# A change to a kernel

A Trainium2 kernel in raw Bass. Each change is traced through the code before it is run; then its result is given, and at the end why.

## The inputs

The reference program's inputs, by name, type and shape:

~~~text
L0_attn_resid: float32 [4, 1024, 256]
L0_attn_norm_w: float32 [256]
L0_attn_skip_w: float32 [512, 256]
L0_attn_in_w: float32 [512, 256]
L0_attn_conv_w: float32 [512, 4]
L0_attn_conv_b: float32 [512]
L0_attn_wd1: float32 [128, 512]
L0_attn_wd2: float32 [512, 128]
L0_attn_wd2_b: float32 [512]
L0_attn_wB: float32 [16, 512]
L0_attn_wC: float32 [16, 512]
L0_attn_A_log: float32 [512, 16]
L0_attn_W_D: float32 [512]
L0_attn_out_w: float32 [256, 512]
L0_ffn_Wr: float32 [256, 8]
L0_ffn_W1: float32 [8, 256, 512]
L0_ffn_V1: float32 [8, 256, 512]
L0_ffn_W2: float32 [8, 512, 256]
~~~

## The kernel

This version passes the check below. Parts that the changes do not touch are left out, as marked.

~~~python
import concourse.bass as bass
from concourse import mybir
from contextlib import ExitStack
F32 = mybir.dt.float32
I32 = mybir.dt.int32
ALU = mybir.AluOpType
ACT = mybir.ActivationFunctionType
AX = mybir.AxisListType
P = 128
BATCH, SEQ, D = 4, 1024, 256
E, N, R, TAPS = 512, 16, 128, 4
EXPERTS, FF, TOPK = 8, 512, 2
EPS = 1e-5
TOKENS = BATCH * SEQ
KD, KE = D // P, E // P
CH = 256
SUB = CH // P
CHUNKS = TOKENS // CH
CPB = SEQ // CH
TT = TOKENS // P
JT = TOKENS * TOPK // P + EXPERTS
GROUPS = ((0, SUB), (SUB, TT))
STAT_VAR, STAT_RMS, STAT_LN = (1, 19), (9, 27), (18, 36)
STAT_LOGITS, STAT_MASK, STAT_END = 39, 58, 76
# ... lines 25 to 36 stand in the diff
    1: [2, 2, 5, 10, 17],
    14: [2, 2, 4, 11, 16],
    15: [2, 2, 5, 9, 13],
    "other": [2, 2, 4, 11, 13],
}
F_PLACES = {
    0: [1, 3, 4, 6, 8, 9, 11, 13, 13, 15, 16, 17, 20, 21, 21, 23, 25, 27],
    1: [1, 4, 6, 6, 9, 12, 13, 14, 16, 17, 19, 20, 21, 23, 24, 25, 31],
    14: [1, 5, 8, 10, 10, 13, 13, 14, 16, 16, 19, 20, 21, 22, 23, 25, 26, 28],
    15: [1, 4, 8, 9, 15, 16, 18, 21, 23, 24, 25, 26, 27, 29],
    "other": [0, 1, 7, 8, 10, 11, 13, 14, 15, 16, 20, 21, 22, 22, 24, 27, 28, 31],
}
# ... lines 49 to 58 stand in the diff
def pieces(c):
    at = [[] for _ in range(2 * N)]
    def put(table, kinds, chunk):
        for place, kind in zip(table.get(c, table["other"]), kinds):
            at[place].append((kind + (chunk,)) if len(kind) > 1 else (kind[0], 0, chunk))
    if c >= 1:
        put(O_PLACES, O_PIECES, c - 1)
    if c + 1 < CHUNKS:
        put(B_PLACES, B_PIECES, c + 1)
    places = F_PLACES.get(c, F_PLACES["other"])
    if c == 0:
        work = [("R", i) for i in range(TT // 2 + 2)]
    elif c == 1:
        work = [("D", i) for i in range(TT // 2)] + [("FB", -1)]
    elif c < LAST_FFN:
        first = TPC * (c - FIRST_FFN)
        work = [(kind, first + k) for k in range(TPC) for kind in ("FA", "FB", "FC")]
    elif c == LAST_FFN:
        work = [("FA", JT), ("FC", JT)] + [("S", t) for t in range(len(places) - 2)]
    else:
        work = [("S", t) for t in range(TT - SUB - len(places), TT - SUB)]
    assert len(work) == len(places)
    for place, piece in zip(places, work):
        at[place].append(piece)
    if c == CHUNKS - 1:
        for q, place in enumerate(LAST_GATE):
            at[place].append(("O2", q, c))
    if c == 0:
        for place, kind in zip(RA_PLACES, ("RA", "RC", "RD", "RP", "RB", "RE")):
            at[place].append((kind,))
    return at
def prologue():
# ... lines 91 to 101 stand in the diff
def ahead(t):
    return [0, 1] if t == 0 else [t + 1] if t < TT - SUB else []
def banks_of(piece):
    kind = piece[0]
    if kind == "B2":
        return ["G"] if piece[1] == 0 else ["V"]
    if kind == "O3":
        return ["H"] if piece[1] == 0 else ["V"]
    if kind == "FA":
        return (["H"] if piece[1] < JT else []) + (["G"] if piece[1] > 0 else [])
    if kind == "FB":
        return (["V"] if piece[1] >= 0 else []) + (["X"] if piece[1] + 1 < JT else [])
    if kind == "FC":
# ... lines 115 to 121 stand in the diff
    begins = {}
    uses, count = {}, {"H": 0, "V": 0, "X": 0, "G": 0}
    def walk(piece):
        for b in banks_of(piece):
            uses[b, piece] = count[b]
            count[b] += 1
    for piece in order:
# ... lines 129 to 131 left out
        for place in pieces(c):
            for piece in place:
                walk(piece)
    for piece in epilogue():
        walk(piece)
    return uses, begins
def mamba_moe(nc, x, norm_w, skip_wT, in_wT, conv_w, conv_b, wd1T, wd2T, wd2_b, wBCT, A_log, W_D, out_wT,
              Wr, W1, V1, W2, ident, tri, cst, out):
    USES, BEGINS = count_uses()
    ctx = ExitStack()
    with ctx:
        def sb(name, shape, dt=F32):
            return ctx.enter_context(nc.sbuf_tensor(name, shape, dt))
        def sem(name):
            return ctx.enter_context(nc.semaphore(name))
# ... lines 147 to 152 stand in the diff
        v1 = sb("v1", [P, EXPERTS * WE])
        w2 = sb("w2", [P, EXPERTS * WE])
        inw = sb("inw", [P, KD, E])
        skw = sb("skw", [P, KD, E])
        wd1 = sb("wd1", [P, KE, R])
        wd2 = sb("wd2", [P, E])
        wbc = sb("wbc", [P, KE, 2 * N])
        outw = sb("outw", [P, KE, D])
# ... lines 161 to 167 left out
        idn = sb("idn", [P, P])
# ... lines 169 to 183 left out
        xch = sb("xch", [P, 2, SUB, D])
        rnT = sb("rnT", [P, 2, KD, CH])
        xin = sb("xin", [P, KE, TAPS - 1 + CH])
        xc = sb("xc", [P, KE, CH])
        tap = sb("tap", [P, 2, CH])
        tqB = sb("tqB", [P, 2, CH])
# ... lines 190 to 203 stand in the diff
        th = sb("th", [P, FF])
        g1 = sb("g1", [P, FF])
# ... lines 206 to 217 stand in the diff
        ld_small = sem("ld_small")
        ld_late = sem("ld_late")
        ld_x = [sem(f"ld_x{i}") for i in range(4)]
        bst = sem("bst")
# ... lines 222 to 230 left out
        full = {b: sem("full_" + b) for b in "HVXG"}
        free = {b: sem("free_" + b) for b in "HVXG"}
# ... lines 233 to 238 left out
        x2r = sem("x2r")
        dtr = sem("dtr")
        spx = sem("spx")
        dlt = sem("dlt")
        uu = sem("uu")
        tqo = sem("tqo")
# ... lines 245 to 252 stand in the diff
        s_hT = sem("s_hT")
        s_acc = sem("s_acc")
        xn_r = sem("xn_r")
# ... lines 256 to 270 left out
        def at_least(eng, s, value):
            if value > 0:
                eng.wait_ge(s, value)
        def wait_full(eng, b, piece):
            at_least(eng, full[b], USES[b, piece] + 1)
        def wait_free(eng, b, piece):
            at_least(eng, free[b], USES[b, piece])
        def wait_taken(eng, b, piece):
            at_least(eng, free[b], USES[b, piece] + 1)
        def gate_place(q, c):
            return tqB[:, :, :] if q == 1 and c == CHUNKS - 1 else tqO[:, :, :]
        def add_delta(eng, ops, c):
            eng.wait_ge(spx, 6 * c + 6)
            wait_taken(eng, "V", ("B4", 0, c))
            ops.tensor_tensor(delta[:, c % 2, :, :], delta[:, c % 2, :, :], y1[:, :, :], ALU.add).then_inc(dlt, 1)
# ... lines 286 to 292 stand in the diff
            ops.tensor_tensor(y1[:, 2 * q:2 * q + 2, :], y1[:, 2 * q:2 * q + 2, :], gate_place(q, c),
                              ALU.mult).then_inc(gate, 1)
        FIRST_LOADS, SMALL_LOADS, LATE_LOADS = 5, 7, 5
# ... lines 296 to 298 left out
        def _(sp):
            def load_quarter(t):
                sp.dma_start(xall[:, t:t + 8, :], x_rows[t * P:(t + 8) * P, :].rearrange("(t p) d -> p t d", p=P)).then_inc(ld_x[t // 8], 16)
            def load_chunk(c):
                if c >= 2:
                    wait_full(sp, "G", ("B1", 0, c - 2))
                sp.dma_start(xch[:, c % 2, :, :], x_rows[c * CH:(c + 1) * CH, :].rearrange("(s p) d -> p s d", p=P)).then_inc(ld_xch[c % 2], 16)
            def load_tile(j):
                if j >= 2:
                    wait_full(sp, "X", ("FB", j - 3))
                sp.dma_start(tok[:, j % 2, :], xbuf[j * P:(j + 1) * P, :]).then_inc(ld_xs[j % 2], 16)
            def load_sum(t):
                i = t % 2
                at_least(sp, o_out[i], 16 * (t // 2))
                sp.dma_start(sbuf_x[i], x_rows[t * P:(t + 1) * P, :]).then_inc(ld_s[i], 16)
# ... lines 314 to 323 stand in the diff
                    t = SUB * c + s
                    if c < CHUNKS - 1:
                        sp.dma_start(mbuf[t * P:(t + 1) * P, :], mst[:, s, :]).then_inc(m_out[s], 16)
                elif kind == "R" and piece[1] < 8:
                    sp.wait_ge(zero_set, 2)
                    a0, a1 = piece[1] * JT // 8, (piece[1] + 1) * JT // 8
                    sp.dma_start(xbuf.rearrange("(p a) d -> p a d", p=P)[:, a0:a1, :],
                                 gT[:, 0:D].unsqueeze(1).to_broadcast([P, a1 - a0, D])).then_inc(zeroed, 16)
                elif kind == "D" and piece[1] == TT // 2 - 1:
                    sp.wait_ge(xn_r, 2 * TT)
                    sp.dma_start(w1[:, :].rearrange("p (e k f) -> p e k f", e=EXPERTS, k=KD), W1.rearrange("e (k p) f -> p e k f", p=P)).then_inc(ld_w, 16)
                elif kind == "RE":
                    sp.wait_ge(stat, STAT_END)
                    sp.dma_start(v1[:, :].rearrange("p (e k f) -> p e k f", e=EXPERTS, k=KD), V1.rearrange("e (k p) f -> p e k f", p=P)).then_inc(ld_w, 16)
                    sp.dma_start(w2[:, :].rearrange("p (e k f) -> p e k f", e=EXPERTS, k=FF // P), W2.rearrange("e (k p) f -> p e k f", p=P)).then_inc(ld_w, 16)
                elif kind == "FB" and piece[1] == -1:
                    for i in range(RING):
                        sp.wait_ge(disp[i], 16 * 2 * TT // RING)
                    load_tile(0)
                    load_tile(1)
                elif kind == "FA" and piece[1] + 2 < JT:
                    load_tile(piece[1] + 2)
                elif kind == "FC" and piece[1] > 0:
                    j = piece[1] - 1
                    wait_taken(sp, "X", piece)
                    sp.dma_start(ybuf[j * P:(j + 1) * P, :], tok[:, 2 + j % 2, :]).then_inc(y_out[j % 2], 16)
                elif kind == "LD":
                    load_sum(TT - 1)
                elif kind == "S":
                    t = piece[1]
                    if t == 0:
                        for k in range(2):
                            sp.wait_ge(y_out[k], 16 * JT // 2)
                    for tn in ahead(t):
                        load_sum(tn)
                    sp.wait_ge(sums, 3 * (t + 1))
                    sp.dma_start(out_rows[t * P:(t + 1) * P, :], sbuf_m[t % 2]).then_inc(o_out[t % 2], 16)
# ... lines 361 to 369 left out
            ):
                for dst, src in loads:
                    sp.dma_start(dst, src).then_inc(done, 16)
            for t in range(0, TT, 8):
                load_quarter(t)
            for dst, src in [(wrt[:, :, :], Wr.rearrange("(k p) e -> p k e", p=P)),
                             (outw[:, :, :], out_wT.rearrange("(k p) d -> p k d", p=P)),
                             (skw[:, :, :], skip_wT.rearrange("(k p) e -> p k e", p=P)),
                             (trim, tri), (csts, cst)]:
                sp.dma_start(dst, src).then_inc(ld_late, 16)
# ... lines 380 to 388 stand in the diff
                sp.wait_ge(o_out[i], 16 * TT // 2)
                sp.wait_ge(m_out[i], 16 * (CHUNKS - 1))
                sp.wait_ge(y_out[i], 16 * JT // 2)
        @block.scalar
        def _(act):
            act.dma_start(idn[:, :], ident).then_inc(ld_first, 16)
# ... lines 395 to 402 left out
            act.wait_ge(ld_first, 16 * FIRST_LOADS)
            def exps(u):
                c, n = divmod(u, N)
# ... lines 406 to 420 stand in the diff
                    c = piece[2]
                    act.wait_ge(ld_xch[c % 2], 16 * (c // 2 + 1))
                    for s in range(SUB):
                        t = SUB * c + s
                        nc.scalar.activation(xch[:, c % 2, s, :], xch[:, c % 2, s, :], ACT.Identity,
                                             bias=nm2[:, t:t + 1], scale=s2[:, t:t + 1]).then_inc(z_done, 1)
                    wait_full(act, "G", piece)
                    if c >= 2:
                        wait_full(act, "G", ("O2", 1, c - 2))
                    for k in range(KD):
                        ins = nc.scalar.activation(rnT[:, c % 2, k, :], bank["G"][:, k * CH:(k + 1) * CH], ACT.Identity,
                                                   scale=nw[:, k:k + 1])
                    ins.then_inc(free["G"], 1)
                elif kind == "B2":
# ... lines 435 to 437 left out
                    if q == 0:
# ... lines 439 to 442 left out
                        else:
                            src = xin[:, :, CH:CH + TAPS - 1]
                        nc.scalar.activation(xin[:, :, 0:TAPS - 1], src, ACT.Copy).then_inc(halo, 1)
                    act.wait_ge(halo, c + 1)
                    wait_full(act, b, piece)
                    nc.scalar.activation(xin[:, 2 * q:2 * q + 2, TAPS - 1:], bank[b][:, :].rearrange("p (k t) -> p k t", k=2),
                                         ACT.Copy).then_inc(free[b], 1)
                elif kind == "X2":
# ... lines 451 to 464 stand in the diff
                                         ACT.Copy).then_inc(free["G"], 1)
                elif kind == "B4":
                    c = piece[2]
                    if c >= 1:
                        at_least(act, dlt, c)
                    if c >= 2:
                        wait_full(act, "V", ("O3", 1, c - 2))
                        act.wait_ge(uu, c - 1)
                    for q, b in enumerate("HV"):
                        wait_full(act, b, piece)
                        for i in range(2):
# ... lines 476 to 478 left out
                            ins = nc.scalar.activation(delta[:, c % 2, e, :], bank[b][:, i * CH:(i + 1) * CH], ACT.Relu,
                                                       bias=db[:, e:e + 1])
                        ins.then_inc(free[b], 1)
                elif kind == "SP":
                    c = piece[2]
                    act.wait_ge(spx, 6 * c + 4)
                    nc.scalar.activation(y1[:, :, :], y1[:, :, :], ACT.Exp, scale=-1.0).then_inc(spx, 1)
                    act.wait_ge(spx, 6 * c + 5)
# ... lines 487 to 497 stand in the diff
                    if c < CHUNKS - 1:
                        at_least(act, gate, 2 * c + q)
# ... lines 500 to 505 stand in the diff
                    s, c = piece[1], piece[2]
                    b = "HV"[s]
                    t = SUB * c + s
                    wait_full(act, b, piece)
                    at_least(act, m_out[s], 16 * c)
                    nc.scalar.activation(mst[:, s, :], bank[b][:, 0:D], ACT.Identity, bias=nmr[:, t:t + 1]).then_inc(free[b], 1)
                elif kind == "R":
                    i = piece[1]
                    if i < TT // 2:
                        if i >= 2:
                            wait_full(act, "V", ("R", i - 1))
                        for t in (2 * i, 2 * i + 1):
                            nc.scalar.activation(tok[:, t % 4, :], xall[:, t, :], ACT.Identity, bias=nmr[:, t:t + 1],
                                                 scale=rstd[:, t:t + 1]).then_inc(xn_r, 1)
                    if 1 <= i <= TT // 2:
                        for k, t in enumerate((2 * i - 2, 2 * i - 1)):
                            wait_full(act, "HV"[k], piece)
                            at_least(act, lgt, t - 1)
                            nc.scalar.activation(xT[:, k, :, :], bank["HV"[k]][:, 0:D].rearrange("p (k t) -> p k t", k=KD),
                                                 ACT.Copy).then_inc(free["HV"[k]], 1)
# ... lines 526 to 528 left out
                elif kind == "D":
                    for t in (2 * piece[1], 2 * piece[1] + 1):
# ... lines 531 to 534 left out
                        nc.scalar.activation(ring[t % RING], xall[:, t, :], ACT.Identity, bias=nmr[:, t:t + 1],
                                             scale=rstd[:, t:t + 1]).then_inc(xn_r, 1)
# ... lines 537 to 546 left out
                elif kind == "FB":
                    j = piece[1]
                    if j + 1 < JT:
# ... lines 550 to 552 left out
                        nc.scalar.activation(xT[:, (j + 1) % 2, :, :], bank["X"][:, 0:D].rearrange("p (k t) -> p k t", k=KD),
                                             ACT.Copy).then_inc(free["X"], 1)
                    if j >= 0:
                        wait_full(act, "V", piece)
                        nc.scalar.activation(vs[:, :], bank["V"][:, :], ACT.Copy).then_inc(free["V"], 1)
                elif kind == "FC" and piece[1] > 0:
# ... lines 559 to 564 left out
                    nc.scalar.activation(tok[:, 2 + j % 2, :], bank["X"][:, 0:D], ACT.Copy).then_inc(free["X"], 1)
            for piece in prologue():
                if piece == ("X2", 0, 0):
                    act.wait_ge(ld_small, 16 * SMALL_LOADS)
                    nc.scalar.activation(Am[:, :, :], Am[:, :, :], ACT.Exp).then_inc(aprep, 1)
                if piece == ("ST",):
                    roots(1)
                do(piece)
            act.wait_ge(wprep, 5)
            exps(0)
# ... lines 575 to 583 stand in the diff
        @block.gpsimd
        def _(pool):
            nc.gpsimd.memset(gT[:, :], 0.0).then_inc(zero_set, 1)
            nc.gpsimd.memset(edge[:, :, :], 0.0).then_inc(zero_set, 1)
            pool.wait_ge(ld_small, 16 * SMALL_LOADS)
            for w, k in ((wd1[:, :, :], 0.5), (wbc[:, :, 0:N], 0.25), (wbc[:, :, N:2 * N], 0.5), (WD[:, :], 0.5)):
                nc.gpsimd.tensor_scalar(w, w, k, 1.0, ALU.mult, ALU.mult).then_inc(wprep, 1)
            pool.wait_ge(aprep, 1)
# ... lines 592 to 603 stand in the diff
                    nc.gpsimd.indirect_dma_start(
                        out=gbuf[t % 2][:, k * D:(k + 1) * D], out_offset=None, in_=ybuf,
                        in_offset=bass.IndirectOffsetOnAxis(ap=sl[:, t:t + 1], axis=0)).then_inc(gat[t % 2], 16)
            def do(piece):
                kind = piece[0]
                if kind == "R" and piece[1] == 2:
                    pool.wait_ge(ld_late, 16 * LATE_LOADS)
                    nc.gpsimd.tensor_scalar(outw[:, :, :], outw[:, :, :], 0.5, 1.0, ALU.mult, ALU.mult).then_inc(wprep, 1)
                elif kind == "CV" and piece[2] not in DVE_CONV:
                    e, c = piece[1], piece[2]
# ... lines 614 to 620 stand in the diff
                                                       ALU.mult, ALU.mult if w else ALU.add)
                    product(xc[:, e, :], 0, cb[:, e:e + 1]).then_inc(cvs, 1)
                    product(tap[:, 0, :], 1, 1.0).then_inc(cvs, 1)
                    product(tap[:, 1, :], 2, 1.0).then_inc(cvs, 1)
                    pool.wait_ge(cvs, first + 3)
                    nc.gpsimd.tensor_tensor(xc[:, e, :], xc[:, e, :], tap[:, 0, :], ALU.add).then_inc(cvs, 1)
                    pool.wait_ge(cvs, first + 4)
                    product(tap[:, 0, :], 3, 1.0).then_inc(cvs, 1)
                    nc.gpsimd.tensor_tensor(xc[:, e, :], xc[:, e, :], tap[:, 1, :], ALU.add).then_inc(cvs, 1)
                    pool.wait_ge(cvs, first + 6)
                    nc.gpsimd.tensor_tensor(xc[:, e, :], xc[:, e, :], tap[:, 0, :], ALU.add).then_inc(conv, 1)
                    pool.wait_ge(conv, KE * c + e + 1)
# ... lines 633 to 668 left out
            for c in range(CHUNKS):
                at = pieces(c)
                for n in range(N):
# ... lines 672 to 674 left out
                    for piece in at[2 * n]:
                        do(piece)
                    pool.wait_ge(s_scan, 4 * u + 4)
                    nc.gpsimd.tensor_copy(carry[:, n, :], hb[:, u % 2, :, CH - 1]).then_inc(s_cc, 1)
                    for piece in at[2 * n + 1]:
                        do(piece)
            for piece in epilogue():
                do(piece)
# ... lines 683 to 699 stand in the diff
                    at_least(pe, s_acc, 2 * (u - 1) + s + 1)
                    for e in range(KE):
                        mm = pe.transpose(hps[s][:, e * P:(e + 1) * P], hb[:, u % 2, e, s * P:(s + 1) * P], idn[:, :])
                    mm.then_inc(s_hT, 1)
            def do(piece):
                kind = piece[0]
                if kind == "B1":
                    c = piece[2]
                    wait_free(pe, "G", piece)
                    for s in range(SUB):
                        pe.wait_ge(z_done, SUB * c + s + 1)
                        for k in range(KD):
                            mm = pe.transpose(bank["G"][:, k * CH + s * P:k * CH + (s + 1) * P],
                                              xch[:, c % 2, s, k * P:(k + 1) * P], idn[:, :])
                    mm.then_inc(full["G"], 1)
                elif kind == "B2" or kind == "O2":
# ... lines 716 to 719 left out
                    wait_taken(pe, "G", ("B1", 0, c))
                    for i in range(2):
                        e = 2 * q + i
                        for k in range(KD):
                            mm = pe.matmul(bank[b][:, i * CH:(i + 1) * CH], w[:, k, e * P:(e + 1) * P],
                                           rnT[:, c % 2, k, :], start=(k == 0), stop=(k == KD - 1))
                    mm.then_inc(full[b], 1)
                elif kind == "B3":
                    c = piece[2]
                    wait_free(pe, "G", piece)
                    pe.wait_ge(x2r, 2 * c + 2)
# ... lines 731 to 734 left out
                    for s in range(SUB):
                        for k in range(KE):
                            mm = pe.matmul(bank["G"][:, CH + s * 2 * N:CH + (s + 1) * 2 * N], x2[:, c % 2, k, s * P:(s + 1) * P],
                                           wbc[:, k, :], start=(k == 0), stop=(k == KE - 1))
                    mm.then_inc(full["G"], 1)
                elif kind == "B4":
                    c = piece[2]
                    wait_taken(pe, "G", ("B3", 0, c))
                    for q, b in enumerate("HV"):
                        wait_free(pe, b, piece)
                        for i in range(2):
                            e = 2 * q + i
                            mm = pe.matmul(bank[b][:, i * CH:(i + 1) * CH], wd2[:, e * P:(e + 1) * P], dtT[:, :],
                                           start=True, stop=True)
# ... lines 749 to 760 stand in the diff
                    for q, b in enumerate("HV"):
                        wait_free(pe, b, piece)
                        for s in range(SUB):
                            for i in range(2):
                                e = 2 * q + i
                                mm = pe.transpose(bank[b][:, i * CH + s * P:i * CH + (s + 1) * P],
                                                  yac[:, c % 2, s, e * P:(e + 1) * P], idn[:, :])
                        mm.then_inc(full[b], 1)
                elif kind == "O3":
# ... lines 770 to 775 left out
                    for k in range(KE):
                        mm = pe.matmul(bank[b][:, 0:D], y1[:, k, s * P:(s + 1) * P], outw[:, k, :],
                                       start=(k == 0), stop=(k == KE - 1))
                    mm.then_inc(full[b], 1)
                elif kind == "R":
# ... lines 781 to 783 left out
                    if i >= 2:
                        for k, t in enumerate((2 * i - 4, 2 * i - 3)):
                            wait_taken(pe, "HV"[k], ("R", i - 1))
                            for kd in range(KD):
                                mm = pe.matmul(bank["X"][:, t * EXPERTS:(t + 1) * EXPERTS], xT[:, k, kd, :], wrt[:, kd, :],
                                               start=(kd == 0), stop=(kd == KD - 1))
                            mm.then_inc(lgt, 1)
                    if 1 <= i <= TT // 2:
                        for k, t in enumerate((2 * i - 2, 2 * i - 1)):
                            wait_free(pe, "HV"[k], piece)
                            pe.wait_ge(xn_r, t + 1)
                            for kd in range(KD):
                                mm = pe.transpose(bank["HV"[k]][:, kd * P:(kd + 1) * P], tok[:, t % 4, kd * P:(kd + 1) * P], idn[:, :])
# ... lines 797 to 803 left out
                elif kind == "FA":
                    j = piece[1]
                    if j < JT:
# ... lines 807 to 812 left out
                        for k in range(KD):
                            mm = pe.matmul(bank["H"][:, :], xT[:, j % 2, k, :], w1[:, bass.ds(col + k * FF, FF)],
                                           start=(k == 0), stop=(k == KD - 1))
                        mm.then_inc(full["H"], 1)
                    if j > 0:
                        wait_free(pe, "G", piece)
                        pe.wait_ge(s_g, j)
                        for k in range(FF // P):
                            mm = pe.transpose(bank["G"][:, k * P:(k + 1) * P], vs[:, k * P:(k + 1) * P], idn[:, :])
                        mm.then_inc(full["G"], 1)
                elif kind == "FB":
                    j = piece[1]
                    if j + 1 < JT:
# ... lines 826 to 829 left out
                        for k in range(KD):
                            mm = pe.transpose(bank["X"][:, k * P:(k + 1) * P], tok[:, (j + 1) % 2, k * P:(k + 1) * P], idn[:, :])
                        mm.then_inc(full["X"], 1)
                    if j >= 0:
                        wait_free(pe, "V", piece)
                        for k in range(KD):
                            mm = pe.matmul(bank["V"][:, :], xT[:, j % 2, k, :], v1[:, bass.ds(columns[j] + k * FF, FF)],
                                           start=(k == 0), stop=(k == KD - 1))
                        mm.then_inc(full["V"], 1)
                elif kind == "FC" and piece[1] > 0:
                    j = piece[1] - 1
                    wait_taken(pe, "G", ("FA", j + 1))
                    wait_free(pe, "X", piece)
                    for k in range(FF // P):
                        mm = pe.matmul(bank["X"][:, 0:D], gT[:, k * P:(k + 1) * P], w2[:, bass.ds(columns[j] + k * D, D)],
                                       start=(k == 0), stop=(k == FF // P - 1))
                    mm.then_inc(full["X"], 1)
            columns = {}
            for piece in prologue():
                do(piece)
            for c in range(CHUNKS):
# ... lines 851 to 857 stand in the diff
                        turn_states(u - 1)
                    for piece in at[2 * n + 1]:
                        do(piece)
            turn_states(N * CHUNKS - 1)
            for piece in epilogue():
                do(piece)
        @block.vector
        def _(dve):
# ... lines 866 to 872 left out
            def statistics(g):
# ... lines 874 to 896 left out
                link(v.tensor_tensor(r, r, var, ALU.mult))
# ... lines 898 to 901 left out
                link(v.tensor_tensor(s, s, rs, ALU.mult))
                link(v.scalar_tensor_tensor(out=nmr[:, t0:t1], in0=mean, scalar=-1.0, in1=rs, op0=ALU.mult, op1=ALU.mult))
                link(v.scalar_tensor_tensor(out=nm2[:, t0:t1], in0=mean, scalar=-1.0, in1=s, op0=ALU.mult, op1=ALU.mult))
# ... lines 905 to 920 stand in the diff
                if n == 0 and c >= 2:
                    wait_full(dve, "V", ("O1", 0, c - 2))
                for s in range(SUB):
                    dve.wait_ge(s_hT, 2 * u + s + 1)
                    at_least(dve, s_acc, 2 * (u - 1) + s + 1)
                    scale = BC[:, c % 2, s, N + n:N + n + 1]
# ... lines 927 to 968 left out
            def router_counts():
# ... lines 970 to 972 left out
                v.tensor_copy(tot, bank["V"][:, 0:TT * EXPERTS].rearrange("p (t e) -> p t e", t=TT)).then_inc(free["V"], 1)
# ... lines 974 to 985 left out
                v.tensor_tensor(slot, inc, bank["H"][:, 0:TT * EXPERTS].rearrange("p (t e) -> p t e", t=TT), ALU.add).then_inc(free["H"], 1)
                wait_taken(dve, "H", ("RP",))
            def router_slots():
# ... lines 989 to 1001 left out
                link(v.tensor_scalar(fl, fl, float(EXPERTS - 1), float(WE), ALU.min, ALU.mult))
                link(v.tensor_copy(te[:, :], fl))
                assert done[0] == STAT_END, done
            def do(piece):
                kind = piece[0]
                if kind == "CV" and piece[2] in DVE_CONV:
# ... lines 1008 to 1015 stand in the diff
                    for w in range(1, TAPS):
                        dve.wait_ge(cvd, first + w)
                        v.scalar_tensor_tensor(out=xc[:, e, :], in0=xin[:, e, w:w + CH], scalar=cw[:, e, w:w + 1],
                                               in1=xc[:, e, :], op0=ALU.mult, op1=ALU.add).then_inc(cvd if w < TAPS - 1 else conv, 1)
                elif kind == "X2":
                    q, c = piece[1], piece[2]
                    dve.wait_ge(tqb, 2 * c + q + 1)
                    if q == 0 and c >= 2:
                        dve.wait_ge(uu, c - 1)
                    v.scalar_tensor_tensor(out=x2[:, c % 2, 2 * q:2 * q + 2, :], in0=tqB[:, :, :], scalar=1.0,
                                           in1=xc[:, 2 * q:2 * q + 2, :], op0=ALU.add, op1=ALU.mult).then_inc(x2r, 1)
                elif kind == "O1":
# ... lines 1028 to 1030 left out
                    if c >= 1:
                        wait_full(dve, "V", ("O3", 1, c - 1))
                    dve.wait_ge(dlt, min(c + 2, CHUNKS))
# ... lines 1034 to 1074 left out
                    v.scalar_tensor_tensor(out=g1[:, :], in0=th[:, :], scalar=1.0, in1=bank["H"][:, :],
                                           op0=ALU.add, op1=ALU.mult).then_inc(free["H"], 1)
                elif kind == "S":
# ... lines 1078 to 1082 left out
                    else:
                        dve.wait_ge(ld_s[i], 32 * (t // 2) + 16)
                        mamba = mst[:, i, :]
                        wait_taken(dve, "HV"[i], ("O3", i, CHUNKS - 1))
                        dve.wait_ge(o_out[i], 16 * (t // 2))
                    v.scalar_tensor_tensor(out=sbuf_m[i], in0=sbuf_x[i], scalar=r1[:, t:t + 1], in1=mamba,
                                           op0=ALU.mult, op1=ALU.add).then_inc(sums, 1)
                    dve.wait_ge(gat[i], 32 * (t // 2 + 1))
                    for k, wt in enumerate((wt1, wt2)):
                        dve.wait_ge(sums, 3 * t + k + 1)
                        v.scalar_tensor_tensor(out=sbuf_m[i], in0=gbuf[i][:, k * D:(k + 1) * D], scalar=wt[:, t:t + 1],
                                               in1=sbuf_m[i], op0=ALU.mult, op1=ALU.add).then_inc(sums, 1)
            dve.wait_ge(ld_first, 16 * FIRST_LOADS)
            for piece in prologue():
                do(piece)
            for c in range(CHUNKS):
                at = pieces(c)
# ... lines 1100 to 1105 stand in the diff
                        sum_states(u - 1)
                    for piece in at[2 * n + 1]:
                        do(piece)
            sum_states(N * CHUNKS - 1)
            for piece in epilogue():
                do(piece)
# ... lines 1112 to 1137 left out
~~~

## The check

Each version is built for the chip and then run in the instruction-level simulator with its race detector on. The run must end, and the outputs must be finite and agree with the reference within bounds. A version can fail by a data race, a semaphore race, a deadlock, NaN or inf, wrong values, a read of memory that it has not written, or a refusal by the build. The simulator fills memory that was never written with NaN and refuses most reads of bytes that still belong to an earlier tile. The race detector takes semaphore waits and drains, with what follows from them, as order. Queue order serves between TensorE's matmuls and transposes, except in the row-tile case below; on another engine it does not order a compute instruction's write after an earlier compute instruction's read, whatever the distance. It also counts as data races, when nothing orders them, two engines on one PSUM bank and 32-partition quadrant, reads included; two matmuls from different row tiles of one tiling mode into one bank and quadrant; and two Pool instructions in which different Q7 cores both read or both write the same 16 partitions, the cores being counted from each operand's start partition. A wait on an engine's compute instruction covers its earlier compute instructions. Most reads of SBUF or PSUM bytes last written under another tensor's name are refused, padding included.

## Change 1, to the kernel above

~~~diff
--- before.py
+++ after.py
@@ -25,12 +25,12 @@
 SLOTS = JT * P
 WE = KD * FF
 assert WE == (FF // P) * D
-B_PIECES = [("B1",), ("B2", 0), ("CV", 0), ("B2", 1), ("CV", 1), ("X2", 0), ("CV", 2), ("CV", 3), ("X2", 1), ("B3",), ("B4",), ("SP",), ("DL",), ("U",), ("B5",)]
+B_PIECES = [("B1",), ("B2", 0), ("CV", 0), ("B2", 1), ("CV", 1), ("X2", 0), ("CV", 2), ("CV", 3), ("X2", 1), ("B3",), ("B5",), ("B4",), ("SP",), ("DL",), ("U",)]
 B_PLACES = {
-    0: [3, 5, 7, 8, 9, 10, 12, 14, 17, 18, 22, 23, 24, 24, 28],
-    1: [5, 7, 7, 10, 10, 11, 12, 14, 15, 18, 20, 20, 20, 22, 27],
-    14: [5, 7, 7, 9, 9, 10, 12, 14, 15, 17, 18, 20, 22, 23, 27],
-    "other": [5, 7, 8, 9, 9, 10, 12, 14, 15, 18, 21, 23, 24, 26, 29],
+    0: [3, 5, 7, 8, 9, 10, 12, 14, 17, 18, 20, 22, 23, 24, 24],
+    1: [5, 7, 7, 10, 10, 11, 12, 14, 15, 18, 19, 20, 20, 20, 22],
+    14: [5, 7, 7, 9, 9, 10, 12, 14, 15, 17, 18, 18, 20, 22, 23],
+    "other": [5, 7, 8, 9, 9, 10, 12, 14, 15, 18, 20, 21, 23, 24, 26],
 }
 O_PIECES = [("O1",), ("O2", 0), ("O2", 1), ("O3", 0), ("O3", 1)]
 O_PLACES = {
@@ -49,10 +49,11 @@
 RA_PLACES = [29, 29, 29, 30, 30, 30]
 LAST_GATE = (25, 27)
 DVE_CONV = (0, 1, 2, 14, 15)
-ACT_PRODUCTS = {1: 2, 14: 2}
+DVE_PRODUCTS = {1: (1, 3, 5, 7, 9, 11, 13)}
 DVE_DELTA = (2,)
 DVE_GATE = (0,)
 RING = 8
+BROWS = 8
 FIRST_FFN, LAST_FFN = 2, 14
 TPC = JT // (LAST_FFN - FIRST_FFN)
 assert TPC * 3 == len(F_PLACES["other"])
@@ -91,11 +92,18 @@
     b2 = [("B2", q, 0) for q in range(KE // 2)]
     convs = [("CV", e, 0) for e in range(KE)]
     x2 = [("X2", q, 0) for q in range(KE // 2)]
-    return [("B1", 0, 0)] + b2 + convs + x2 + [(k, 0, 0) for k in ("B3", "B4", "SP", "DL", "U")] + [("ST",), ("B5", 0, 0)]
+    return [("B1", 0, 0)] + b2 + convs + x2 + [(k, 0, 0) for k in ("B3", "B5", "B4", "SP", "DL", "U")] + [("ST",)]
+def on_vector(u):
+    return u % N in DVE_PRODUCTS.get(u // N, ())
+def vector_products(u):
+    return sum(on_vector(w) for w in range(u + 1))
 def gpsimd_products(u):
-    return 2 * (u + 1) - scalar_products(u)
-def scalar_products(u):
-    return sum(share * min(max(u + 1 - N * c, 0), N) for c, share in ACT_PRODUCTS.items())
+    return u + 1 - vector_products(u)
+def row_loads(c, n):
+    if n + BROWS - 1 < N:
+        return [N * c + n + BROWS - 1]
+    first = {13: (0, 1), 14: (2, 3), 15: (4, 5, 6)}.get(n, ())
+    return [N * (c + 1) + k for k in first] if c + 1 < CHUNKS else []
 def epilogue():
     last = CHUNKS - 1
     return [("LD",), ("O1", 0, last), ("O3", 0, last), ("O3", 1, last)] + [("S", t) for t in range(TT - SUB, TT)]
@@ -115,7 +123,7 @@
         return ["X"] if piece[1] > 0 else []
     if kind == "R":
         return ["H", "V"] if 1 <= piece[1] <= TT // 2 else []
-    return {"B1": ["G"], "B3": ["G"], "B4": ["H", "V"], "B5": ["H", "V"], "O1": ["H", "V"], "O2": ["G"],
+    return {"B1": ["G"], "B3": ["G"], "B4": ["H", "V"], "B5": ["G"], "O1": ["H", "V"], "O2": ["G"],
             "RP": ["H", "V"]}.get(kind, [])
 def count_uses():
     order = list(prologue())
@@ -147,6 +155,7 @@
         xbuf = nc.dram_tensor("xbuf", (SLOTS, D), F32, kind="Internal").ap()
         ybuf = nc.dram_tensor("ybuf", (SLOTS, D), F32, kind="Internal").ap()
         mbuf = nc.dram_tensor("mbuf", (TOKENS, D), F32, kind="Internal").ap()
+        brow_d = nc.dram_tensor("brows", (CHUNKS * N, CH), F32, kind="Internal").ap()
         x_rows = x.rearrange("b l d -> (b l) d")
         out_rows = out.rearrange("b l d -> (b l) d")
         w1 = sb("w1", [P, EXPERTS * WE])
@@ -190,14 +199,14 @@
         tqO = sb("tqO", [P, 2, CH])
         x2 = sb("x2", [P, 2, KE, CH])
         delta = sb("delta", [P, 2, KE, CH])
-        uT = sb("uT", [P, 2, SUB, E])
+        ue = sb("ue", [P, 2, KE, CH])
         yac = sb("yac", [P, 2, SUB, E])
         y1 = sb("y1", [P, KE, CH])
         BC = sb("BC", [P, 2, SUB, 2 * N])
         dtT = sb("dtT", [P, CH])
         carry = sb("carry", [P, N, KE])
-        aexp = sb("aexp", [P, 2, KE, CH])
-        ub = sb("ub", [P, 2, SUB, E])
+        bbc = sb("bbc", [P, BROWS, CH])
+        ub = sb("ub", [P, 2, KE, CH])
         hb = sb("hb", [P, 2, KE, CH])
         tok = sb("tok", [P, 4, D])
         xT = sb("xT", [P, 2, KD, P])
@@ -206,12 +215,13 @@
         vs = sb("vs", [P, FF])
         gT = sb("gT", [P, FF])
         mst = sb("mst", [P, 2, D])
+        brow = tqB[0:N, 0, :]
         xall = w1[:, :].rearrange("p (t d) -> p t d", t=TT)
         rt = v1[:, :].rearrange("p (k t e) -> p k t e", k=WE * EXPERTS // (TT * EXPERTS), t=TT)
         trim = w2[:, 0:P]
         ones = w2[:, P:2 * P]
         csts = w2[:, 2 * P:2 * P + cst.shape[1]]
-        bps = [ctx.enter_context(nc.psum_tensor(f"bps{i}", [P, 512], F32)) for i in range(2)]
+        aps = [ctx.enter_context(nc.psum_tensor(f"aps{i}", [P, 512], F32)) for i in range(2)]
         hps = [ctx.enter_context(nc.psum_tensor(f"hps{i}", [P, 512], F32)) for i in range(2)]
         bank = {b: ctx.enter_context(nc.psum_tensor(f"bank{b}", [P, 512], F32)) for b in "HVXG"}
         ld_first = sem("ld_first")
@@ -245,8 +255,9 @@
         gate = sem("gate")
         m_out = [sem("m_out0"), sem("m_out1")]
         s_ub = sem("s_ub")
-        s_uba = sem("s_uba")
-        s_bT = sem("s_bT")
+        s_ubd = sem("s_ubd")
+        brow_w = sem("brow_w")
+        ld_bb = [sem(f"ld_bb{i}") for i in range(BROWS)]
         s_a = sem("s_a")
         s_scan = sem("s_scan")
         s_cc = sem("s_cc")
@@ -286,7 +297,10 @@
         def scale_by_delta(eng, ops, c):
             eng.wait_ge(dlt, c + 1)
             eng.wait_ge(x2r, 2 * c + 2)
-            ops.tensor_tensor(xc[:, :, :], delta[:, c % 2, :, :], x2[:, c % 2, :, :], ALU.mult).then_inc(uu, 1)
+            ops.tensor_tensor(ue[:, c % 2, :, :], delta[:, c % 2, :, :], x2[:, c % 2, :, :], ALU.mult).then_inc(uu, 1)
+        def wait_product(eng, u):
+            at_least(eng, s_ub, gpsimd_products(u))
+            at_least(eng, s_ubd, vector_products(u))
         def apply_gate(eng, ops, q, c):
             wait_taken(eng, "G", ("O2", q, c))
             wait_taken(eng, "HV"[q], ("O1", 0, c))
@@ -314,10 +328,23 @@
                 if t < TT - SUB:
                     sp.wait_ge(m_out[i], 16 * (t // 2 + 1))
                     sp.dma_start(sbuf_m[i], mbuf[t * P:(t + 1) * P, :]).then_inc(ld_s[i], 16)
+            def load_row(u):
+                if u >= BROWS:
+                    wait_product(sp, u - BROWS)
+                if u % N == 0:
+                    sp.wait_ge(brow_w, 16 * (u // N + 1))
+                sp.dma_start(bbc[:, u % BROWS, :], brow_d[u:u + 1, :].to_broadcast([P, CH])).then_inc(ld_bb[u % BROWS], 16)
             def do(piece):
                 kind = piece[0]
                 if kind == "B1" and piece[2] + 1 < CHUNKS:
                     load_chunk(piece[2] + 1)
+                elif kind == "B5":
+                    c = piece[2]
+                    wait_taken(sp, "G", piece)
+                    sp.dma_start(brow_d[N * c:N * (c + 1), :], brow).then_inc(brow_w, 16)
+                    if c == 0:
+                        for u in range(BROWS - 1):
+                            load_row(u)
                 elif kind == "O3":
                     s, c = piece[1], piece[2]
                     wait_taken(sp, "HV"[s], piece)
@@ -380,9 +407,12 @@
             for piece in prologue():
                 do(piece)
             for c in range(CHUNKS):
-                for place in pieces(c):
-                    for piece in place:
+                at = pieces(c)
+                for n in range(N):
+                    for piece in at[2 * n] + at[2 * n + 1]:
                         do(piece)
+                    for u in row_loads(c, n):
+                        load_row(u)
             for piece in epilogue():
                 do(piece)
             for i in range(2):
@@ -406,15 +436,10 @@
                 if n == 0:
                     act.wait_ge(dlt, c + 1)
                 for e in range(KE):
-                    at_least(act, s_scan, 4 * (u - 2) + e + 1)
-                    nc.scalar.activation(aexp[:, u % 2, e, :], delta[:, c % 2, e, :], ACT.Exp,
+                    if e % 2 == 0:
+                        at_least(act, s_scan, 4 * (u - 1) + e + 2)
+                    nc.scalar.activation(aps[e // 2][:, (e % 2) * CH:(e % 2 + 1) * CH], delta[:, c % 2, e, :], ACT.Exp,
                                          scale=Am[:, e, n:n + 1]).then_inc(s_a, 1)
-                if ACT_PRODUCTS.get(c, 0):
-                    wait_taken(act, "V", ("B5", 0, c))
-                    act.wait_ge(s_bT, 2 * (u - 1))
-                    for s in range(SUB - ACT_PRODUCTS[c], SUB):
-                        nc.scalar.activation(ub[:, u % 2, s, :], uT[:, c % 2, s, :], ACT.Identity,
-                                             scale=BC[:, c % 2, s, n:n + 1]).then_inc(s_uba, 1)
             def do(piece):
                 kind = piece[0]
                 if kind == "B1":
@@ -451,14 +476,14 @@
                     q, c = piece[1], piece[2]
                     act.wait_ge(conv, KE * c + 2 * q + 2)
                     at_least(act, x2r, 2 * c + q)
+                    at_least(act, brow_w, 16 * c)
                     nc.scalar.activation(tqB[:, :, :], xc[:, 2 * q:2 * q + 2, :], ACT.Tanh, scale=0.5).then_inc(tqb, 1)
                 elif kind == "B3":
                     c = piece[2]
                     wait_full(act, "G", piece)
-                    at_least(act, s_ub, gpsimd_products(N * (c - 1) - 1))
-                    at_least(act, s_uba, scalar_products(N * (c - 1) - 1))
                     at_least(act, s_acc, 2 * N * (c - 1))
                     if c >= 1:
+                        wait_full(act, "G", ("B5", 0, c - 1))
                         wait_full(act, "V", ("B4", 0, c - 1))
                     nc.scalar.activation(dtT[:, :], bank["G"][:, 0:CH], ACT.Copy)
                     nc.scalar.activation(BC[:, c % 2, :, :], bank["G"][:, CH:CH + SUB * 2 * N].rearrange("p (s n) -> p s n", s=SUB),
@@ -487,11 +512,9 @@
                     nc.scalar.activation(y1[:, :, :], y1[:, :, :], ACT.Ln, bias=1.0).then_inc(spx, 1)
                 elif kind == "B5":
                     c = piece[2]
-                    at_least(act, s_ub, gpsimd_products(N * (c - 1) - 1))
-                    at_least(act, s_uba, scalar_products(N * (c - 1) - 1))
-                    for s, b in enumerate("HV"):
-                        wait_full(act, b, piece)
-                        nc.scalar.activation(uT[:, c % 2, s, :], bank[b][:, :], ACT.Copy).then_inc(free[b], 1)
+                    wait_full(act, "G", piece)
+                    act.wait_ge(x2r, 2 * c + 2)
+                    nc.scalar.activation(brow, bank["G"][0:N, 0:CH], ACT.Copy).then_inc(free["G"], 1)
                 elif kind == "O2":
                     q, c = piece[1], piece[2]
                     wait_full(act, "G", piece)
@@ -500,6 +523,7 @@
                     else:
                         act.wait_ge(gate, 2 * c)
                         act.wait_ge(x2r, 2 * CHUNKS)
+                        act.wait_ge(brow_w, 16 * CHUNKS)
                     nc.scalar.activation(gate_place(q, c), bank["G"][:, :].rearrange("p (k t) -> p k t", k=2), ACT.Tanh,
                                          scale=0.5).then_inc(tqo, 1)
                 elif kind == "O3":
@@ -575,9 +599,11 @@
             for c in range(CHUNKS):
                 at = pieces(c)
                 for n in range(N):
+                    for piece in at[2 * n]:
+                        do(piece)
                     if N * c + n + 1 < N * CHUNKS:
                         exps(N * c + n + 1)
-                    for piece in at[2 * n] + at[2 * n + 1]:
+                    for piece in at[2 * n + 1]:
                         do(piece)
             for piece in epilogue():
                 do(piece)
@@ -592,12 +618,14 @@
             nc.gpsimd.tensor_scalar(Am[:, :, :], Am[:, :, :], -1.0, 1.0, ALU.mult, ALU.mult).then_inc(wprep, 1)
             def products(u):
                 c, n = divmod(u, N)
+                if on_vector(u):
+                    return
                 if n == 0:
-                    wait_taken(pool, "V", ("B5", 0, c))
-                at_least(pool, s_bT, 2 * (u - 1))
-                for s in range(SUB - ACT_PRODUCTS.get(c, 0)):
-                    nc.gpsimd.tensor_scalar(ub[:, u % 2, s, :], uT[:, c % 2, s, :], BC[:, c % 2, s, n:n + 1], 1.0,
-                                            ALU.mult, ALU.mult).then_inc(s_ub, 1)
+                    pool.wait_ge(uu, c + 1)
+                pool.wait_ge(ld_bb[u % BROWS], 16 * (u // BROWS + 1))
+                at_least(pool, s_scan, 4 * (u - 1))
+                nc.gpsimd.tensor_tensor(ub[:, u % 2, :, :], ue[:, c % 2, :, :],
+                                        bbc[:, u % BROWS, :].unsqueeze(1).to_broadcast([P, KE, CH]), ALU.mult).then_inc(s_ub, 1)
             def gather(t):
                 at_least(pool, sums, 3 * (t - 1))
                 for k, sl in enumerate((sl1, sl2)):
@@ -614,7 +642,7 @@
                     b = "G" if e < 2 else "V"
                     wait_taken(pool, b, ("B2", e // 2, c))
                     if c >= 1:
-                        wait_full(pool, "V", ("B5", 0, c - 1))
+                        pool.wait_ge(x2r, 2 * c)
                     first = 6 * (KE * (c - len([k for k in DVE_CONV if k < c])) + e)
                     def product(dst, w, add):
                         return nc.gpsimd.tensor_scalar(dst, xin[:, e, w:w + CH], cw[:, e, w:w + 1], add,
@@ -683,17 +711,6 @@
         @block.tensor
         def _(pe):
             pe.wait_ge(ld_first, 16 * FIRST_LOADS)
-            def turn_products(u):
-                pe.wait_ge(s_ub, gpsimd_products(u))
-                at_least(pe, s_uba, scalar_products(u))
-                for q in range(2):
-                    at_least(pe, s_scan, 4 * (u - 1) + 2 * q + 2)
-                    for s in range(SUB):
-                        for i in range(2):
-                            e = 2 * q + i
-                            mm = pe.transpose(bps[q][:, i * CH + s * P:i * CH + (s + 1) * P],
-                                              ub[:, u % 2, s, e * P:(e + 1) * P], idn[:, :])
-                    mm.then_inc(s_bT, 1)
             def turn_states(u):
                 pe.wait_ge(s_scan, 4 * u + 4)
                 for s in range(SUB):
@@ -749,12 +766,11 @@
                         mm.then_inc(full[b], 1)
                 elif kind == "B5":
                     c = piece[2]
-                    pe.wait_ge(uu, c + 1)
-                    for s, b in enumerate("HV"):
-                        wait_free(pe, b, piece)
-                        for e in range(KE):
-                            mm = pe.transpose(bank[b][:, e * P:(e + 1) * P], xc[:, e, s * P:(s + 1) * P], idn[:, :])
-                        mm.then_inc(full[b], 1)
+                    wait_free(pe, "G", piece)
+                    wait_taken(pe, "G", ("B3", 0, c))
+                    for s in range(SUB):
+                        mm = pe.transpose(bank["G"][0:N, s * P:(s + 1) * P], BC[:, c % 2, s, 0:N], idn[:, :])
+                    mm.then_inc(full["G"], 1)
                 elif kind == "O1":
                     c = piece[2]
                     pe.wait_ge(s_acc, 2 * N * (c + 1))
@@ -851,7 +867,6 @@
                 at = pieces(c)
                 for n in range(N):
                     u = N * c + n
-                    turn_products(u)
                     for piece in at[2 * n]:
                         do(piece)
                     if u >= 1:
@@ -905,16 +920,25 @@
                 link(v.tensor_scalar(r, rs, 1.0, None, ALU.add))
                 assert done[0] == STAT_LN[g]
             statistics(0)
+            def products(u):
+                c, n = divmod(u, N)
+                if n == 0:
+                    dve.wait_ge(uu, c + 1)
+                dve.wait_ge(ld_bb[u % BROWS], 16 * (u // BROWS + 1))
+                at_least(dve, s_scan, 4 * (u - 1))
+                v.tensor_tensor(ub[:, u % 2, :, :], ue[:, c % 2, :, :],
+                                bbc[:, u % BROWS, :].unsqueeze(1).to_broadcast([P, KE, CH]), ALU.mult).then_inc(s_ubd, 1)
             def scans(u):
                 c, n = divmod(u, N)
                 at_least(dve, s_hT, 2 * (u - 1))
                 at_least(dve, s_cc, u - 1)
                 for e in range(KE):
-                    dve.wait_ge(s_a, 4 * u + e + 1)
                     if e % 2 == 0:
-                        dve.wait_ge(s_bT, 2 * u + e // 2 + 1)
+                        dve.wait_ge(s_a, 4 * u + e + 2)
+                    if e == 0:
+                        wait_product(dve, u)
                     first = 0.0 if c % CPB == 0 else carry[:, n, e:e + 1]
-                    v.tensor_tensor_scan(hb[:, u % 2, e, :], aexp[:, u % 2, e, :], bps[e // 2][:, (e % 2) * CH:(e % 2 + 1) * CH],
+                    v.tensor_tensor_scan(hb[:, u % 2, e, :], aps[e // 2][:, (e % 2) * CH:(e % 2 + 1) * CH], ub[:, u % 2, e, :],
                                          first, ALU.mult, ALU.add).then_inc(s_scan, 1)
             def sum_states(u):
                 c, n = divmod(u, N)
@@ -1008,8 +1032,6 @@
                     e, c = piece[1], piece[2]
                     b = "G" if e < 2 else "V"
                     wait_taken(dve, b, ("B2", e // 2, c))
-                    if c >= 1:
-                        wait_full(dve, "V", ("B5", 0, c - 1))
                     first = 3 * (KE * len([k for k in DVE_CONV if k < c]) + e)
                     v.tensor_scalar(xc[:, e, :], xin[:, e, 0:CH], cw[:, e, 0:1], cb[:, e:e + 1],
                                     ALU.mult, ALU.add).then_inc(cvd, 1)
@@ -1100,6 +1122,8 @@
                 for n in range(N):
                     u = N * c + n
                     scans(u)
+                    if on_vector(u + 1):
+                        products(u + 1)
                     for piece in at[2 * n]:
                         do(piece)
                     if u >= 1:
~~~

### Trace

1. Hunks in order.
- B_PIECES/B_PLACES move B5 directly after B3.
- ACT_PRODUCTS becomes DVE_PRODUCTS (odd n from 1 to 13 in chunk 1). BROWS=8 is new, as are the count helpers and `row_loads`.
- B5 uses bank G instead of H and V.
- DRAM `brow_d` is new. `uT` becomes `ue`, `aexp` goes, `bbc` comes, `ub` is reshaped, and `brow` is a view of tqB.
- PSUM `bps` becomes `aps`. Semaphores s_ubd, brow_w and ld_bb[8] come; s_uba and s_bT go.
- U writes ue. SP gets the B5 store and the row loads.
- ACT: exps writes PSUM, the waits of X2/B3/O2 change, B5 becomes a row copy, and exps follows the even pieces.
- Pool: `products` is one tensor_tensor, and CV waits on x2r.
- PE: turn_products goes and B5 transposes BC. DVE: products, scans on aps/ub, and the CV wait goes.

2. Space. uT was 2·2·512·4 = 8192 B and ue is 2·4·256·4 = 8192. aexp was 8192 and bbc is 8·256·4 = 8192. ub stays 8192. PSUM has 2+2+4 = 8 banks as before. No growth.

3. Place tables. Each has 15 entries for 15 pieces. Iteration 0: B3 18, B5 20, B4 22, SP 23, DL and U 24. Iteration 1: 18, 19, 20, 20, 20, 22. Iteration 14: 17, 18, 18, 20, 22, 23. Others: 18, 20, 21, 23, 24, 26. U stands at place 26 or earlier, before the iteration's last n (places 30 and 31), so `wait_ge(uu, c + 1)` for n=0 can be met.

4. Can ACT and DVE meet in an aps bank? exps(u) at e=0 waits s_scan 4(u-1)+2, so both scans of aps[0] for u-1 have ended; at e=2 it waits 4(u-1)+4. DVE waits s_a 4u+2 before it reads aps[0] and 4u+4 before aps[1]. For u=0 the values are -2 and 0, so nothing is waited. Bank by bank the engines alternate. The scan takes one PSUM input and one SBUF input, and ScalarE writes fp32, both legal.

5. ub slots. products(u) waits s_scan 4(u-1), which is scans 0..u-2 and frees ub[u%2]. The scan waits `wait_product(dve, u)`. u=17: gpsimd_products 17 (0..16), vector_products 1. u=18: 18 and 1. The counts agree with who skips. A Pool write after a DVE write in one slot is two products apart with a waited scan between them.

6. bbc ring. The prologue loads rows 0..6; n=0..8 load 16c+7..16c+15; n=13, 14, 15 load 2+2+3 = 7 rows of the next chunk. All 16 rows are covered. Row u waits product u-8, and ld_bb[u%8] expects 16(u//8+1); for row 17 that is 48, from rows 1, 9, 17. One load per slot semaphore is in flight, so partial DMA counts cannot mix.

7. Does a row load read DRAM before the store lands? Row 16c waits brow_w 16(c+1), and later rows are issued by the same SP after that wait. The Trainium skill's DMA page says that queue order is no order between DMAs and that the full completion count is; that count is used. Stores touch distinct rows, and the next store is issued after the previous count was waited on.

8. brow over tqB. ACT B5 waits x2r 2c+2, so DVE has read both tanh halves, and DVE had waited tqb. The next tanh waits brow_w 16c, that is stores 0..c-1. Chunk 15's gate in tqB waits 16·16. The bytes are those of tqB, so no foreign name is involved.

9. B5 values. PE waits for free G and for B3 taken, so BC is written. Input [128,16] transposes to [16,128], at columns 0..127 and 128..255. ACT reads exactly [0:16, 0:256]. Row n, column t is B[t,n], and bbc broadcasts it over channels: ub = ue·B, the same product without turning. B3 rewriting BC[c%2] waits full G of B5(c-1), which covers PE's read in B5(c-2); s_acc 2N(c-1) covers the C columns. Pool no longer reads BC, so the dropped s_ub wait protected nothing left.

10. ue reuse: U(c) overwrites bytes that products of c-2 read. Is that ordered, also on the same engine? U waits x2r 2c+2. X2(c) runs on DVE in iteration c-1 after scans that waited all products of c-2. Through DVE the reads come first.

11. xc after the removed waits. Pool CV waits x2r 2c, and X2 had waited tqb, covering ACT's read. DVE CV has no explicit wait on x2r after DVE's own X2(c-1) reads. Scan 16(c-1) waits its Pool product, which waited uu c, which waited x2r 2c. CV comes later in that iteration. n=0 is never a vector product, so this holds for c=1, 2, 14, 15. Closed by transitivity.

12. Other cover lost with s_bT. delta[c%2], rewritten by ACT B4(c), was read by ACT's exps of c-2; later exps wait scans that waited s_a. If O1(c-1) reads x2 on DVE before X2(c+1) writes it, Pool's apply_gate waits O1 taken and a later Pool product reaches the scan; chunk 0's gate, if DVE runs it as DVE_GATE suggests, waits directly. outw scaled by Pool reaches PE through s_ub, scan and s_scan. hb is guarded by s_hT 2(u-1) and s_cc u-1.

13. Vector products: u=17 on DVE has no uu wait. scans(16) came first and waited s_ub 17, whose Pool product waited uu 2. All operands start at partition 0.

14. Deadlock. ACT iteration u: even pieces, exps(u+1) waiting scan u, odd pieces. DVE runs scan u before the even pieces, and scan u needs exps(u) from iteration u-1. PE runs even pieces before turn_states(u-1). SP in iteration c meets B5(c+1) at place 20 (19 in iteration 1, 18 in 14) before row 16(c+1) at n=13. SP's disp wait at place 31 of iteration 1 delays rows 36..38 only. Uses of G are counted in one common order. No cycle is seen.

15. Left out: Pool's lines that call products ahead, the B2 waits, and parts of O1/O3. The verdict does not rest on them.

16. Weighing: no fault found. The riskiest access is the DVE convolution's write of xc without a wait of its own on x2r, closed by `pool.wait_ge(uu, c + 1)` behind `wait_product(dve, u)`; next is brow inside tqB, closed by `at_least(act, brow_w, 16 * c)`. The forecast is a pass, with a residual risk of a race in unseen lines.

Verdict before the run: it passes the check (chance of passing: 77 in 100).

### Result

The version passed the check. It also gave the right result on a Trainium2 chip.

## Why change 1 passed

A near version failed with a data race:

~~~text
PsumBankConflict: PSUM bank conflict (core 0): DVE READ(aps0) and the earlier Activation WRITE(aps0) both use PSUM bank 0, partitions 0-31, and nothing orders them: the earlier instruction is Activation instruction #31 and engine DVE is only synchronized with Activation instructions through #30.
Prior Instruction I-1514 : ACT Activation out=[dt.float32@aps0_set+256:[[512, 128], [1, 256]]] in=[dt.float32@delta_set+256:[[2048, 128], [1, 256]], 0, dt.float32@Am_set+16:[[64, 128], [1, 1]], 0] func=ActivationFunctionType.Exp  update:S[s_a]++1
[cut]
~~~

From that version to this one:

~~~diff
--- before.py
+++ after.py
@@ -934,5 +934,6 @@
                 at_least(dve, s_cc, u - 1)
                 for e in range(KE):
-                    dve.wait_ge(s_a, 4 * u + e + 1)
+                    if e % 2 == 0:
+                        dve.wait_ge(s_a, 4 * u + e + 2)
                     if e == 0:
                         wait_product(dve, u)
~~~

The riskiest point is sharing an `aps` bank between ScalarE, which now writes the exponentials there, and VectorE, whose scans read them. Each bank holds two halves of `CH` = 256 columns, so the bank, not the half, must be handed over.

`if e % 2 == 0:` with `dve.wait_ge(s_a, 4 * u + e + 2)` makes VectorE wait for both exponentials of a bank. In the other direction, `at_least(act, s_scan, 4 * (u - 1) + e + 2)` holds ScalarE until both earlier scans of that bank have ended.

The near version waits `4 * u + e + 1`. At e=0 only the first half is covered. The message names the write at `aps0_set+256`, with scale at `Am_set+16`: that is e=1, n=0, likely u=0. VectorE was synchronized through #30 and the write is #31, so the two touch one bank though their columns are disjoint.

The deciding rule stands in the message and in the Trainium skill's PSUM page: different engines must be kept apart per bank and quadrant, not per address. That page reports a hardware error and wrong reads for such a collision. The near version on a chip: not run.

The trace in hindsight. The forecast was right. Step 4 decided it: recounted, the waits are 4u+2 and 4u+4 on `s_a`, and 4(u-1)+2 and 4(u-1)+4 on `s_scan`, which alternate each bank.

Step 14 is false in "delays rows 36..38 only": SP issues in order, so row 39, loaded at n=0 of iteration 2, and every later row also queue behind the `disp` wait. No cycle follows from that.

The counts of steps 3, 5, 6 and 13 hold: 17 and 1 at u=17, 18 and 1 at u=18, 48 for row 17. The transitive chain of step 11 holds too.

Step 12 partly guessed at left-out O1 and gate lines. Its doubts, the `xc` doubt and deadlock are settled for the simulator by the pass.

To carry over. When operands move into PSUM with two halves per bank, check that the reader waits for the last write of the whole bank and the writer for the last read of it. A wait that covers only the half being read leaves a bank conflict.
